# A change to a kernel

A Trainium2 kernel in raw Bass for eight cores. Each change is traced through the code before it is run; then its result is given, and at the end why.

## The inputs

From the reference program:

~~~python
kernel_name = 'mk_hybrid_d1_jaxref_1024_b73a17'
~~~

The reference program's inputs, by name, type and shape, before any split over the cores:

~~~text
L0_attn_a_inputs: float32 [8, 2048, 1024]
L0_attn_a_W_qkv: float32 [1024, 3072]
L0_attn_a_W_out: float32 [1024, 1024]
L0_attn_b_Wq: float32 [1024, 1024]
L0_attn_b_Wk: float32 [1024, 1024]
L0_attn_b_Wv: float32 [1024, 1024]
L0_attn_b_Wo: float32 [1024, 1024]
L0_attn_b_lq1: float32 [64]
L0_attn_b_lk1: float32 [64]
L0_attn_b_lq2: float32 [64]
L0_attn_b_lk2: float32 [64]
L0_attn_b_ln_g: float32 [128]
L0_attn_b_ln_b: float32 [128]
L0_ffn_w1: float32 [4096, 1024]
L0_ffn_conv_w: float32 [4096, 1, 3]
L0_ffn_conv_b: float32 [4096]
L0_ffn_w2: float32 [1024, 4096]
~~~

## The kernel

This version passes the check below. Parts that the changes do not touch are left out, as marked.

~~~python
import numpy as np
import ml_dtypes
from contextlib import ExitStack
import concourse.bass as bass
import concourse.mybir as mybir
from concourse.bass_utils import run_bass_kernel_spmd
F32 = mybir.dt.float32
BF16 = mybir.dt.bfloat16
FP8 = mybir.dt.float8e4
OP = mybir.AluOpType
AF = mybir.ActivationFunctionType
AX = mybir.AxisListType
NCORES = 8
NTOK = 2048
D = 1024
TT = NTOK // 128
DC = D // 128
DH = 4096
HC = DH // 128
TCH = 256
NTC = NTOK // TCH
NI = TCH // 128
LN_EPS = 1e-5
MAGIC = 12582912.0
LAM_INIT = float(0.8 - 0.6 * np.exp(-0.3 * 12))
ENGS = ("sync", "vector", "scalar", "tensor", "gpsimd")
def free_ap(t, off, dims):
    return bass.AP(t, off, [[t.ap().ap[0][0], 128]] + dims)
def rows_ap(t, rows, dims):
    return bass.AP(t, 0, [[t.ap().ap[0][0], rows]] + dims)
def barrier(eng, me, S, k):
    if me != "sync":
        eng.drain()
    eng.sem_inc(S["bar_" + me], 1)
    for o in ENGS:
        eng.wait_ge(S["bar_" + o], k)
PRING = 8
class Plan:
    def __init__(self, which):
        self.causal = which == "a"
        self.sizes = (4, 8, 12, 16) if self.causal else (16, 16, 16, 16)
        self.starts = [sum(self.sizes[:k]) for k in range(4)]
        self.hp = sum(self.sizes)
        self.steps = DC * self.hp
        self.pitch = 4 if self.causal else 6
        self.gw = 65 if self.causal else 129
        self.vst = 16 * 65 if self.causal else 8 * 129
        self.epi = (6, 14, 26, 42) if self.causal else (18, 34, 50, 66)
        self.otr = (8, 16, 28, 44) if self.causal else (28, 40, 56, 74)
        self.nrm, self.btr, self.bbc = (34, 35, 36) if self.causal else (49, 51, 53)
        self.small = 1 if self.causal else 0
        self.pv = {}
        for c in range(DC):
            for s0, nk in zip(self.starts, self.sizes):
                d = {4: 2, 8: 3}.get(nk, 4)
                for i in range(nk):
                    p = c * self.hp + s0 + 2 + d + i * (nk - d) // nk
                    self.pv.setdefault(p, []).append(c * self.hp + s0 + i)
    def step(self, n):
        c, o = divmod(n, self.hp)
        gr = max(k for k in range(4) if self.starts[k] <= o)
        i = o - self.starts[gr]
        if not self.causal:
            return c, gr, i, i, 0
        return (c, gr, i, 4 * gr + i, i) if i < 4 else (c, gr, i, i - 4, 0)
    def proj_at(self, p):
        c, o = divmod(p, self.hp)
        k, part = divmod(o, self.pitch)
        return (c + 1, k, part) if c < DC - 1 and k < 8 and part < 4 else None
    def group_at(self, p, table):
        for gr, o in enumerate(table):
            c, rest = divmod(p - o, self.hp)
            if rest == 0 and 0 <= c < DC:
                return 4 * c + gr
        return None
    def acc(self, h, qt):
        if self.causal:
            return h, qt * 65
        return (4 * h + qt) // 3, (4 * h + qt) % 3 * 129
    def wcasts(self, c):
        return 8 + 2 * (c + 1) if c < 2 else 16 + 2 * (c + 1)
def attn_sp(s, g, S, which, src, dst):
    P = Plan(which)
    dr, XIN, WST = g["dr"], g["AXIN"], g["WST"]
    xs, xd = dr[src].tensor, dr[dst].tensor
    wv, ww = (dr["wqkv"], 3 * D) if P.causal else (dr["wv"], D)
    wq, wk = (dr["wqkv"], dr["wqkv"]) if P.causal else (dr["wq"], dr["wk"])
    wo = dr["wouta"] if P.causal else dr["wo"]
    n_w = 0
    def xload(n):
        s.dma_start(XIN[:, (n % 4) * D:(n % 4 + 1) * D],
                    bass.AP(xs, (n % TT) * 128 * D, [[D, 128], [1, D]])
                    ).then_inc(S["ldx%d" % (n % 4)], 16)
    def wload(ap):
        nonlocal n_w
        if n_w >= 2:
            s.wait_ge(S["wcast"], n_w - 1)
        s.dma_start(WST[:, (n_w % 2) * D:(n_w % 2 + 1) * D], ap
                    ).then_inc(S["ldw%d" % (n_w % 2)], 16)
        n_w += 1
    def qk(c):
        for wt, woff in ((wq, 0), (wk, D if P.causal else 0)):
            wload(bass.AP(wt.tensor, woff + c * 128, [[ww, 128], [128 * ww, DC], [1, 128]]))
    for j in range(TT):
        if j >= 4:
            s.wait_ge(S["xn"], j - 3)
        xload(j)
        if j == 3:
            for d in range(DC):
                wload(bass.AP(wv.tensor, d * 128 * ww + (2 * D if P.causal else 0),
                              [[ww, 128], [1, D]]))
        if j == 5:
            qk(0)
        if j == 8:
            qk(1)
    for d in range(DC):
        wload(bass.AP(wo.tensor, d * 128 * D, [[D, 128], [1, D]]))
    for c in range(2, DC):
        qk(c)
    s.wait_ge(S["xn"], TT)
    for j in range(4):
        xload(TT + j)
    for j in range(TT):
        s.wait_ge(S["oadd"], j + 1)
        s.dma_start(bass.AP(xd, j * 128 * D, [[D, 128], [1, D]]),
                    XIN[:, (j % 4) * D:(j % 4 + 1) * D]).then_inc(S["stx%d" % (j % 4)], 16)
        if 2 <= j and j + 2 < TT:
            s.wait_ge(S["stx%d" % ((j - 2) % 4)], 16 * ((j - 2) // 4 + 1))
            xload(TT + j + 2)
    for k in range(4):
        s.wait_ge(S["stx%d" % k], 16 * (TT // 4))
def attn_pe(t, g, S, which):
    P = Plan(which)
    XLNT, VB, OPR, WV, WQK, QT, KT, PR, SQ, CID, CIDF = (
        g[n] for n in ("XLNT", "VB", "OPR", "WV", "WQK", "QT", "KT", "PR", "SQ", "CID", "CIDF"))
    SC = (g["s0"], g["s1"])
    OB = [g[n] for n in (("o0a", "o1a") if P.causal else ("o0b", "o1b", "o2b"))]
    MB = (g["m0" + which], g["m1" + which])
    used = [0, 0]
    def take(b):
        if used[b]:
            t.wait_ge(S["mev%d" % b], used[b])
        used[b] += 1
    def xtr(j):
        t.wait_ge(S["xn"], j + 1)
        if j >= 2:
            t.wait_ge(S["xcol"], j - 1)
        for d in range(DC):
            i = t.transpose(g["xt%d" % (j % 2)][:, d * 128:(d + 1) * 128],
                            g["XB"][:, (j % 2) * D + d * 128:(j % 2) * D + (d + 1) * 128], CID[:])
        i.then_inc(S["xtr"], 1)
    def vproj(j):
# ... lines 153 to 155 left out
        for half in range(2):
            for d in range(DC):
                if j == 0 and half == 0:
                    t.wait_ge(S["wcast"], d + 1)
                i = t.matmul(SC[j % 2][:, half * 512:(half + 1) * 512],
                             XLNT[:, d * NTOK + j * 128:d * NTOK + (j + 1) * 128],
                             WV[:, d * D + half * 512:d * D + (half + 1) * 512],
                             start=(d == 0), stop=(d == DC - 1))
        i.then_inc(S["vproj"], 1)
    def proj(c, k, part):
        tc, w0 = k // 2, (c % 2) * 2 * D + (k % 2) * D
        if part == 0:
            t.wait_ge(S["wcast"], P.wcasts(c))
            take(0)
        for d in (2 * part, 2 * part + 1):
            i = t.matmul(MB[0][:, 0:512], WQK[:, w0 + d * 128:w0 + (d + 1) * 128],
                         XLNT[:, d * NTOK + tc * 512:d * NTOK + (tc + 1) * 512],
                         start=(d == 0), stop=(d == DC - 1))
        if part == 3:
            i.then_inc(S["proj"], 1)
    def norms(c):
        t.wait_ge(S["sq"], 8 * (c + 1))
        take(P.small)
        for k in range(8):
            for q in range(4):
                n = (k % 2) * 16 + k // 2 * 4 + q
                i = t.matmul(MB[P.small][:, 2 * n:2 * n + 2],
                             SQ[:, k * 512 + q * 128:k * 512 + (q + 1) * 128],
                             g["CHALF"][:], start=True, stop=True)
        i.then_inc(S["nrm"], 1)
    def bound_rows(c):
        t.wait_ge(S["nmax"], c + 1)
        take(P.small)
        for k in range(2):
            i = t.transpose(MB[P.small][0:2, k * 128:(k + 1) * 128],
                            g["LC"][:, 16 + 2 * k:18 + 2 * k], CIDF[:])
        i.then_inc(S["btr"], 1)
    def bound_all(c):
        t.wait_ge(S["bdiag"], c + 1)
        take(P.small)
        t.matmul(MB[P.small][:, 0:2], g["ONES"][0:2, :], g["LC"][0:2, 24:26],
                 start=True, stop=True).then_inc(S["bbc"], 1)
    def scores(n):
        c, gr, i, kt, r = P.step(n)
        if n >= 2:
            t.wait_ge(S["exp"], n - 1)
        else:
            t.wait_ge(S["vev"], TT)
        sc, b = SC[n % 2], (c % 2) * NTOK
        for h in range(2):
            mm = t.matmul(sc[:, h * 512 + r * 128:(h + 1) * 512],
                          KT[h * 64:(h + 1) * 64, b + kt * 128:b + (kt + 1) * 128],
                          QT[h * 64:(h + 1) * 64, b + gr * 512 + r * 128:b + (gr + 1) * 512],
                          start=True, stop=True, tile_position=(h * 64, 0))
        mm.then_inc(S["score"], 1)
    def pv(n):
        c, gr, i, kt, r = P.step(n)
        if i == 0:
            if 4 * c + gr:
                t.wait_ge(S["ofree"], 4 * c + gr)
            else:
                t.wait_ge(S["xcol"], TT)
        t.wait_ge(S["exp"], n + 1)
        if P.causal and i < 4:
            t.wait_ge(S["mask"], (4 * c + gr) * 4 + i + 1)
        seen = set()
        for h in range(2):
            for qt in range(r, 4):
                bank, col = P.acc(h, qt)
                v0 = kt * P.vst + ((2 * c + h) if P.causal else c) * P.gw
                mm = t.matmul(OB[bank][:, col:col + P.gw],
                              PR[:, (n % PRING) * 1024 + h * 512 + qt * 128:
                                 (n % PRING) * 1024 + h * 512 + (qt + 1) * 128],
                              VB[:, v0:v0 + P.gw],
                              start=(i == 0 and bank not in seen), stop=False,
                              skip_group_check=True)
                seen.add(bank)
        mm.then_inc(S["pv"], 1)
    def otr(G):
        t.wait_ge(S["onorm"], G + 1)
        take(P.small)
        for qt in range(4):
            i = t.transpose(g["mt"][:, qt * 128:(qt + 1) * 128],
                            g["NB"][:, qt * 128:(qt + 1) * 128], CID[:])
        i.then_inc(S["otr"], 1)
    if not P.causal:
        t.wait_ge(S["lam"], 1)
        take(0)
        t.matmul(MB[0][:, 0:1], g["CONESF"][0:1, :], g["SR2"][0:1, 133:134],
                 start=True, stop=True).then_inc(S["lambc"], 1)
    xtr(0)
    xtr(1)
    for j in range(TT):
        vproj(j)
        if j + 2 < TT:
            xtr(j + 2)
        if j % 4 == 3:
            for k in (j // 2 - 1, j // 2):
                for part in range(4):
                    proj(0, k, part)
    norms(0)
    bound_rows(0)
    bound_all(0)
    for p in range(P.steps + 12):
        if p < P.steps:
            scores(p)
        for n in P.pv.get(p, ()):
            pv(n)
        pj = P.proj_at(p)
        if pj:
            proj(*pj)
        c, o = divmod(p, P.hp)
        if c < DC - 1:
            if o == P.nrm:
                norms(c + 1)
            if o == P.btr:
                bound_rows(c + 1)
            if o == P.bbc:
                bound_all(c + 1)
        G = P.group_at(p, P.otr)
        if G is not None:
            otr(G)
    t.wait_ge(S["wcast"], 3 * DC + 8)
    t.wait_ge(S["exp"], P.steps)
    for j in range(TT):
        t.wait_ge(S["epi"], 4 * (DC - 1) + j // 4 + 1)
        if j >= 2:
            t.wait_ge(S["oadd"], j - 1)
        for half in range(2):
            for c in range(DC):
                i = t.matmul(SC[j % 2][:, half * 512:(half + 1) * 512],
                             OPR[:, c * NTOK + j * 128:c * NTOK + (j + 1) * 128],
                             WV[:, c * D + half * 512:c * D + (half + 1) * 512],
                             start=(c == 0), stop=(c == DC - 1))
        i.then_inc(S["oproj"], 1)
def attn_act(s, g, S, which):
    P = Plan(which)
    VB, PR, LC = g["VB"], g["PR"], g["LC"]
    SC = (g["s0"], g["s1"])
    def xln(j):
        s.wait_ge(S["xrs"], j + 1)
        if j >= 2:
            s.wait_ge(S["xtr"], j - 1)
        s.activation(g["XB"][:, (j % 2) * D:(j % 2 + 1) * D],
                     g["AXIN"][:, (j % 4) * D:(j % 4 + 1) * D], AF.Identity,
                     scale=g["RS"][:, j % 2:j % 2 + 1],
                     bias=g["RS"][:, 2 + j % 2:3 + j % 2]).then_inc(S["xn"], 1)
    def vev(j):
        s.wait_ge(S["vproj"], j + 1)
        s.activation(free_ap(VB, j * P.vst + 1, [[P.gw, 1024 // (P.gw - 1)], [1, P.gw - 1]]),
                     SC[j % 2][:], AF.Copy).then_inc(S["vev"], 1)
# ... lines 307 to 316 left out
    for n in range(P.steps):
        c, gr, i, kt, r = P.step(n)
        if n % P.hp == 0:
            s.wait_ge(S["bias"], c + 1)
        s.wait_ge(S["score"], n + 1)
        if n >= PRING:
            s.wait_ge(S["pv"], n - PRING + 1)
        w = [[512, 2], [1, 512 - r * 128]]
        s.activation(free_ap(PR, (n % PRING) * 1024 + r * 128, w),
                     free_ap(SC[n % 2], r * 128, w), AF.Exp, scale=0.125,
                     bias=LC[:, 28 + c % 2:29 + c % 2]).then_inc(S["exp"], 1)
def attn_pool(p_, g, S, which):
    P = Plan(which)
    WST, WV, WQK, LC, RS, SQ = (g[n] for n in ("WST", "WV", "WQK", "LC", "RS", "SQ"))
    n_w = n_ln = 0
    def cast(dst):
        nonlocal n_w
        p_.wait_ge(S["ldw%d" % (n_w % 2)], 16 * (n_w // 2 + 1))
        p_.tensor_copy(dst, WST[:, (n_w % 2) * D:(n_w % 2 + 1) * D]).then_inc(S["wcast"], 1)
        n_w += 1
    def qk(c):
        if c >= 2:
            p_.wait_ge(S["proj"], 8 * (c - 1))
        for k in range(2):
            w0 = (c % 2) * 2 * D + k * D
            cast(WQK[:, w0:w0 + D])
    def xrs(j):
        p_.wait_ge(S["xvar"], j + 1)
        if j >= 2:
            p_.wait_ge(S["xn"], j - 1)
        b = j % 2
        p_.tensor_tensor(RS[:, b:b + 1], RS[:, 4 + b:5 + b], RS[:, 8:9], OP.pow
                         ).then_inc(S["xpow"], 1)
        p_.wait_ge(S["xpow"], j + 1)
        p_.tensor_tensor(RS[:, 2 + b:3 + b], RS[:, 6 + b:7 + b], RS[:, b:b + 1], OP.mult
                         ).then_inc(S["xrs"], 1)
    def squares(c, k):
        p_.wait_ge(S["pjev"], 8 * c + k + 1)
        if c:
            p_.wait_ge(S["nrm"], c)
        src = g["QT" if k % 2 == 0 else "KT"]
        o = (c % 2) * NTOK + k // 2 * 512
        p_.tensor_tensor(SQ[:, k * 512:(k + 1) * 512], src[:, o:o + 512], src[:, o:o + 512],
                         OP.mult).then_inc(S["sq"], 1)
    def bias(c):
        p_.wait_ge(S["bmax"], c + 1)
        p_.tensor_tensor(LC[:, 27:28], LC[:, 26:27], RS[:, 9:10], OP.pow).then_inc(S["bpow"], 1)
        p_.wait_ge(S["bpow"], c + 1)
        p_.tensor_scalar(LC[:, 28 + c % 2:29 + c % 2], LC[:, 27:28], -0.125, None, OP.mult
                         ).then_inc(S["bias"], 1)
    def headln(G):
        p_.wait_ge(S["ovar"], G + 1)
        p_.tensor_tensor(LC[:, 40:44], LC[:, 36:40], free_ap(RS, 8, [[0, 4], [1, 1]]), OP.pow
                         ).then_inc(S["opow"], 1)
        p_.wait_ge(S["opow"], G + 1)
        p_.tensor_tensor(LC[:, 44:48], free_ap(LC, 32, [[1, 4]]), LC[:, 40:44], OP.mult
                         ).then_inc(S["ors"], 1)
    for j in range(TT):
        xrs(j)
        if j == 2:
            for d in range(DC):
                cast(WV[:, d * D:(d + 1) * D])
        if j == 5:
            qk(0)
        if j == 8:
            qk(1)
    for k in range(8):
        squares(0, k)
    bias(0)
    for p in range(P.steps + 12):
        pj = P.proj_at(p)
        c, o = divmod(p, P.hp)
        if pj and pj[2] == 3:
            squares(pj[0], pj[1])
        if c == 0 and o % P.pitch == 0 and o // P.pitch < DC:
            d = o // P.pitch
            if d == 0:
                p_.wait_ge(S["vproj"], TT)
            cast(WV[:, d * D:(d + 1) * D])
        if c + 2 < DC and o == 7 * P.pitch + 4:
            qk(c + 2)
        if c < DC - 1 and o == P.bbc + 1:
            bias(c + 1)
        if not P.causal:
            G = P.group_at(p, [e + 2 for e in P.epi])
            if G is not None:
                headln(G)
def attn_dve(v, g, S, which):
    P = Plan(which)
    XLNT, VB, OPR, QT, KT, PR, LC, RS, XIN, F = (
        g[n] for n in ("XLNT", "VB", "OPR", "QT", "KT", "PR", "LC", "RS", "AXIN", "FSC"))
    SC = (g["s0"], g["s1"])
    OB = [g[n] for n in (("o0a", "o1a") if P.causal else ("o0b", "o1b", "o2b"))]
    MB = (g["m0" + which], g["m1" + which])
    U, NB = g["AU"], g["NB"]
    def xstat(j):
# ... lines 413 to 425 left out
    def xcol(j):
        v.wait_ge(S["xtr"], j + 1)
        v.tensor_copy(free_ap(XLNT, j * 128, [[NTOK, DC], [1, 128]]),
                      free_ap(g["xt%d" % (j % 2)], 0, [[128, DC], [1, 128]])
                      ).then_inc(S["xcol"], 1)
    def pjev(c, k):
        v.wait_ge(S["proj"], 8 * c + k + 1)
        dst = QT if k % 2 == 0 else KT
        o = (c % 2) * NTOK + k // 2 * 512
        v.tensor_copy(dst[:, o:o + 512], MB[0][:, 0:512])
        v.drain().then_inc(S["pjev"], 1)
        v.sem_inc(S["mev0"], 1)
    def nmax(c):
        v.wait_ge(S["nrm"], c + 1)
        v.tensor_reduce(LC[:, 16:20], free_ap(MB[P.small], 0, [[32, 2], [1, 2], [2, 16]]),
                        AX.X, OP.max)
        v.drain().then_inc(S["nmax"], 1)
        v.sem_inc(S["mev%d" % P.small], 1)
    def bdiag(c):
        v.wait_ge(S["btr"], c + 1)
        v.tensor_reduce(LC[0:2, 20:22], rows_ap(MB[P.small], 2, [[128, 2], [1, 128]]), AX.X, OP.max)
        v.drain()
        v.tensor_tensor(LC[0:2, 22:23], LC[0:2, 20:21], LC[0:2, 21:22], OP.mult)
        v.drain()
        v.tensor_scalar(LC[0:2, 24:26], g["CIDF"][0:2, 0:2], LC[0:2, 22:23], None, OP.mult)
        v.drain().then_inc(S["bdiag"], 1)
        v.sem_inc(S["mev%d" % P.small], 1)
    def bmax(c):
        v.wait_ge(S["bbc"], c + 1)
        v.tensor_reduce(LC[:, 26:27], MB[P.small][:, 0:2], AX.X, OP.max)
        v.drain().then_inc(S["bmax"], 1)
        v.sem_inc(S["mev%d" % P.small], 1)
    def mask(n):
        c, gr, i, kt, r = P.step(n)
        if i >= 4:
            return
        v.wait_ge(S["exp"], n + 1)
        w = free_ap(PR, (n % PRING) * 1024 + r * 128, [[512, 2], [1, 128]])
        v.tensor_tensor(w, w, free_ap(g["TRI"], 0, [[0, 2], [1, 128]]), OP.mult
                        ).then_inc(S["mask"], 1)
    def sums_a(G):
        v.wait_ge(S["pv"], (G // 4) * P.hp + P.starts[G % 4] + P.sizes[G % 4])
        for h in range(2):
            v.reciprocal(LC[:, 4 * h:4 * h + 4], free_ap(OB[h], 0, [[65, 4], [1, 1]]))
        v.drain()
        if G:
            v.wait_ge(S["otr"], G)
        for h in range(2):
            v.tensor_tensor(free_ap(NB, h * 64, [[128, 4], [1, 64]]),
                            free_ap(OB[h], 1, [[65, 4], [1, 64]]),
                            free_ap(LC, 4 * h, [[1, 4], [0, 64]]), OP.mult)
        v.drain().then_inc(S["onorm"], 1)
        v.sem_inc(S["ofree"], 1)
    def sums_b(G):
        v.wait_ge(S["pv"], 16 * (G + 1))
        v.reciprocal(LC[:, 0:3], free_ap(OB[0], 0, [[129, 3], [1, 1]]))
        v.reciprocal(LC[:, 3:6], free_ap(OB[1], 0, [[129, 3], [1, 1]]))
        v.reciprocal(LC[:, 6:8], free_ap(OB[2], 0, [[129, 2], [1, 1]]))
        v.drain()
        v.tensor_scalar(LC[:, 8:12], LC[:, 4:8], g["LAMN"][:, 0:1], None, OP.mult)
        v.tensor_tensor(free_ap(U, 0, [[128, 3], [1, 128]]),
                        free_ap(OB[0], 1, [[129, 3], [1, 128]]),
                        free_ap(LC, 0, [[1, 3], [0, 128]]), OP.mult)
        v.tensor_scalar(U[:, 384:512], OB[1][:, 1:129], LC[:, 3:4], None, OP.mult)
        v.drain()
        for qt in range(4):
            bank, col = P.acc(1, qt)
            u = U[:, qt * 128:(qt + 1) * 128]
            v.scalar_tensor_tensor(u, OB[bank][:, col + 1:col + 129], LC[:, 8 + qt:9 + qt], u,
                                   OP.mult, OP.add)
        v.drain().then_inc(S["ofree"], 1)
    def stats_b(G):
        for qt in range(4):
            v.bn_stats(F[:, 14 + 6 * qt:20 + 6 * qt], U[:, qt * 128:(qt + 1) * 128])
        v.drain()
        for qt in range(4):
            v.bn_aggr(F[:, 38 + 2 * qt:40 + 2 * qt], F[:, 14 + 6 * qt:20 + 6 * qt])
        v.drain()
        v.tensor_scalar(LC[:, 32:36], free_ap(F, 38, [[2, 4], [1, 1]]), -1.0, None, OP.mult)
        v.tensor_scalar(LC[:, 36:40], free_ap(F, 39, [[2, 4], [1, 1]]), LN_EPS, None, OP.add)
        v.drain().then_inc(S["ovar"], 1)
    def norm_b(G):
        v.wait_ge(S["ors"], G + 1)
        if G:
            v.wait_ge(S["otr"], G)
        for qt in range(4):
            v.tensor_scalar(NB[:, qt * 128:(qt + 1) * 128], U[:, qt * 128:(qt + 1) * 128],
                            LC[:, 40 + qt:41 + qt], LC[:, 44 + qt:45 + qt], OP.mult, OP.add)
        v.drain().then_inc(S["onorm"], 1)
    def epi(G):
        v.wait_ge(S["otr"], G + 1)
        c, gr = divmod(G, 4)
        dst = OPR[:, c * NTOK + gr * 512:c * NTOK + (gr + 1) * 512]
        if P.causal:
            v.tensor_copy(dst, g["mt"][:, 0:512])
        else:
            v.tensor_scalar(dst, g["mt"][:, 0:512], g["LNC"][:, 0:1], g["LNC"][:, 1:2],
                            OP.mult, OP.add)
        v.drain().then_inc(S["epi"], 1)
        v.sem_inc(S["mev%d" % P.small], 1)
    xstat(0)
    xstat(1)
# ... lines 528 to 546 left out
    for j in range(TT):
        if j + 3 < TT:
            xstat(j + 3)
        if j + 1 < TT:
            xcol(j + 1)
        if j % 4 == 3:
            for k in (j // 2 - 1, j // 2):
                pjev(0, k)
    nmax(0)
    bdiag(0)
    bmax(0)
    for p in range(P.steps + 12):
        c, o = divmod(p, P.hp)
        if P.causal and 1 <= p <= P.steps:
            mask(p - 1)
        pj = P.proj_at(p)
        if pj and pj[2] == 3:
            pjev(pj[0], pj[1])
        if c < DC - 1 and o == P.nrm:
            nmax(c + 1)
        G = P.group_at(p, P.epi)
        if G is not None:
            if P.causal:
                sums_a(G)
            else:
                sums_b(G)
        if not P.causal:
            G = P.group_at(p, [e + 1 for e in P.epi])
            if G is not None:
                stats_b(G)
        if c < DC - 1 and o == P.btr:
            bdiag(c + 1)
        if not P.causal:
            G = P.group_at(p, [e + 3 for e in P.epi])
            if G is not None:
                norm_b(G)
        if c < DC - 1 and o == P.bbc:
            bmax(c + 1)
        G = P.group_at(p, P.otr)
        if G is not None:
            epi(G)
    for j in range(TT):
        v.wait_ge(S["oproj"], j + 1)
        v.wait_ge(S["ldx%d" % (j % 4)], 16 * ((TT + j) // 4 + 1))
        x = XIN[:, (j % 4) * D:(j % 4 + 1) * D]
        v.tensor_tensor(x, SC[j % 2][:], x, OP.add).then_inc(S["oadd"], 1)
NABS = 16
WCOL = DH * D // 128 // NABS
def weight_tiles():
    out = []
    for wi in range(2):
        rows, cols = (DH, D) if wi == 0 else (D, DH)
        for r in range(rows // 128):
            for s_ in range(cols // 1024):
                out.append((wi, r * 128 * cols + s_ * 1024, cols, r, s_))
    return out
def wprep_sp(s, g, S):
# ... lines 604 to 619 left out
def wprep_act(s, g, S):
    WIN, WB = g["WIN"], g["WB"]
# ... lines 622 to 626 left out
    for n in range(len(weight_tiles())):
# ... lines 628 to 630 left out
        s.activation(WB[:, (n % 2) * 1024:(n % 2 + 1) * 1024],
                     WIN[:, (n % 8) * 1024:(n % 8 + 1) * 1024], AF.Copy,
                     bias=-MAGIC).then_inc(S["wtern"], 1)
def wprep_dve(v, g, S):
    WIN, ACC, SR2, PERS, PSS = (g[n] for n in ("WIN", "ACC", "SR2", "PERS", "w_s"))
    for n in range(0, 2 * NABS, 2):
        v.wait_ge(S["ldabs%d" % (n % 4)], 16 * (n // 4 + 1))
        v.tensor_reduce(ACC[:, n:n + 1], WIN[:, (n % 4) * WCOL:(n % 4 + 1) * WCOL],
                        AX.X, OP.add, apply_absolute_value=True).then_inc(S["wabs_v"], 1)
    v.wait_ge(S["wabs_s"], NABS)
    v.drain()
# ... lines 642 to 658 left out
    tiles = weight_tiles()
    for n in range(len(tiles) + 2):
        if n < len(tiles):
# ... lines 662 to 665 left out
            v.drain()
            v.tensor_scalar(w, w, -1.0, MAGIC, OP.max, OP.add).then_inc(S["wround"], 1)
        k = n - 2
        if k >= 0:
# ... lines 670 to 675 left out
            v.tensor_copy(dst, free_ap(g["w_t%d" % (k % 4)], 0, [[128, 8], [1, 128]]),
                          saturate=False).then_inc(S["wev"], 1)
def wprep_pe(t, g, S):
    PSS, SR2 = g["w_s"], g["SR2"]
    t.wait_ge(S["wacc"], 1)
    t.matmul(PSS[0:1, 0:2], g["CONESCOL"][:], g["ACC"][:, 32:34],
             start=True, stop=True).then_inc(S["wsum"], 1)
    t.wait_ge(S["wscale"], 1)
    t.matmul(PSS[:, 8:12], g["CONESF"][0:1, :], SR2[0:1, 2:6],
             start=True, stop=True).then_inc(S["wbc"], 1)
    for n in range(len(weight_tiles())):
        t.wait_ge(S["wtern"], n + 1)
# ... lines 688 to 694 left out
LAG = 10
RING = 48
QRING = 16
NS = NTC * HC
XW = TCH + 2
POS = NS + HC + LAG
def prelude_at(s):
    j = 2 * (s // 32) + 3 + (s % 32) // 16
    return j if s < NS and j < TT else None
# ... lines 704 to 706 left out
    def xin(j):
        if j >= 2:
            s.wait_ge(S["xn"], j - 1)
        s.dma_start(X[:, (j % 2) * D:(j % 2 + 1) * D],
                    bass.AP(xs, j * 128 * D, [[D, 128], [1, D]])).then_inc(S["ldx%d" % (j % 2)], 16)
# ... lines 712 to 752 left out
def ffn_pe(t, g, S, reload):
    W1T, W2T, XQT, HQ = g["W1T"], g["W2T"], g["XQT"], g["HQ"]
    def xtr(j):
        t.wait_ge(S["xq"], j + 1)
        if j:
            t.wait_ge(S["xcol"], j)
        for c in range(DC):
            i = t.transpose(g["f_t"][:, c * 128:(c + 1) * 128],
                            g["XQ"][:, (j % 2) * D + c * 128:(j % 2) * D + (c + 1) * 128],
                            g["CID"][:])
        i.then_inc(S["xtr"], 1)
    def first(n):
        i, ch = n // HC, n % HC
        if ch == 0:
            t.wait_ge(S["xcol"], min(TT, 2 * i + 3))
            t.wait_ge(S["xpad"], 2 if i == NTC - 1 else 1)
        if reload and i == 0 and ch % 8 == 0:
# ... lines 770 to 773 left out
        for d in range(DC):
            mm = t.matmul(g["f_h%d" % (n % 2)][:, 0:XW],
                          W1T[:, d * DH + ch * 128:d * DH + (ch + 1) * 128],
                          XQT[:, x0 + d * XW:x0 + (d + 1) * XW],
                          start=(d == 0), stop=(d == DC - 1))
        mm.then_inc(S["h"], 1)
    def second(m):
        i, ch = m // HC, m % HC
# ... lines 782 to 793 left out
        if ch == HC - 1:
            mm.then_inc(S["y"], 1)
        elif m % 4 == 3:
            mm.then_inc(S["hqfree"], 1)
    xtr(0)
    xtr(1)
    xtr(2)
    for p in range(POS):
# ... lines 802 to 812 left out
        if 0 <= i < NTC and p % HC == 3:
            t.wait_ge(S["hmax"], i + 1)
            for k in range(NI):
                mm = t.transpose(g["f_s"][:, k * 128:(k + 1) * 128],
                                 g["AM"][:, k * 128:(k + 1) * 128], g["CIDF"][:])
            mm.then_inc(S["hmaxt"], 1)
        if 0 <= i < NTC and p % HC == 5:
            t.wait_ge(S["hdiag"], i + 1)
            mm = t.matmul(g["f_s"][:, 256:512], g["ONES"][:], g["DG"][:],
                          start=True, stop=True)
            mm.then_inc(S["hbc"], 1)
def ffn_act(s, g, S):
    XIN, XN, XQT, HS = g["XIN"], g["XN"], g["XQT"], g["HS"]
    CW, CB = g["CONVP"], g["CONVB"]
    def xln(j):
        s.wait_ge(S["xrs"], j + 1)
        if j >= 2:
            s.wait_ge(S["xq"], j - 1)
        s.activation(XN[:, (j % 2) * D:(j % 2 + 1) * D], XIN[:, (j % 2) * D:(j % 2 + 1) * D],
                     AF.Identity, scale=g["RS"][:, j % 2:j % 2 + 1],
                     bias=g["RS"][:, 2 + j % 2:3 + j % 2]).then_inc(S["xn"], 1)
    def xev(j):
        i = j // 2
# ... lines 836 to 853 left out
    for p in range(NS + HC):
        if p < NS:
            s.wait_ge(S["h"], p + 1)
            s.activation(g["T0"][:, (p % 2) * TCH:(p % 2 + 1) * TCH],
                         g["f_h%d" % (p % 2)][:, 0:TCH], AF.Identity,
                         scale=CW[:, (p % HC) * 3:(p % HC) * 3 + 1],
                         bias=CB[:, p % HC:p % HC + 1]).then_inc(S["tap0"], 1)
        n = p - 1
        if 0 <= n < NS:
# ... lines 863 to 868 left out
            if n % 4 == 3:
                G = n // 4
# ... lines 871 to 887 left out
def ffn_pool(p_, g, S):
    HS, RS = g["HS"], g["RS"]
    p_.memset(free_ap(g["XQT"], 0, [[XW, DC], [1, 1]]), 0.0).then_inc(S["xpad"], 1)
    def xrs(j):
        p_.wait_ge(S["xvar"], j + 1)
        if j >= 2:
            p_.wait_ge(S["xn"], j - 1)
        b = j % 2
        p_.tensor_tensor(RS[:, b:b + 1], RS[:, 4 + b:5 + b], RS[:, 8:9], OP.pow
                         ).then_inc(S["xpow"], 1)
        p_.wait_ge(S["xpow"], j + 1)
        p_.tensor_tensor(RS[:, 2 + b:3 + b], RS[:, 6 + b:7 + b], RS[:, b:b + 1], OP.mult
                         ).then_inc(S["xrs"], 1)
    for j in range(3):
        xrs(j)
    for p in range(POS):
# ... lines 904 to 910 left out
        G = (p - HC - LAG + 3) // 4
# ... lines 912 to 920 left out
def ffn_dve(v, g, S):
    XIN, XN, HS, HQ, F, RS = (g[n] for n in ("XIN", "XN", "HS", "HQ", "FSC", "RS"))
    CW, AM, U, T0 = g["CONVP"], g["AM"], g["U"], g["T0"]
# ... lines 924 to 936 left out
    def xscale(j):
        b = j % 2
        v.wait_ge(S["xn"], j + 1)
        v.tensor_reduce(F[:, 16:17], XN[:, b * D:(b + 1) * D], AX.X, OP.max,
                        apply_absolute_value=True)
        v.drain()
        v.tensor_scalar(F[:, 18 + b:19 + b], F[:, 16:17], 1e-5, 1.0 / 127, OP.max, OP.mult)
        v.drain()
        v.reciprocal(F[:, 20 + b:21 + b], F[:, 18 + b:19 + b])
        v.drain()
    def xround(j):
        b = j % 2
        if j >= 2:
            v.wait_ge(S["xtr"], j - 1)
        x = XN[:, b * D:(b + 1) * D]
        v.tensor_scalar(x, x, F[:, 20 + b:21 + b], MAGIC, OP.mult, OP.add)
        v.drain()
        v.tensor_scalar(g["XQ"][:, b * D:(b + 1) * D], x, MAGIC, F[:, 18 + b:19 + b],
                        OP.subtract, OP.mult).then_inc(S["xq"], 1)
# ... lines 956 to 960 left out
    for p in range(POS + 1):
# ... lines 962 to 985 left out
        if p % 4 == 1 and p > 1 and (p - 5) // 4 < NS // 4:
            G = (p - 5) // 4
# ... lines 988 to 1015 left out
        G = (p - HC - LAG + 2) // 4
        if p >= HC + LAG - 2 and (p - HC - LAG + 2) % 4 == 0 and G < NS // 4:
            v.wait_ge(S["hm"], G + 1)
            if G >= 4:
                done = G - 3
                v.wait_ge(S["hqfree"], done - done // 8)
                if done // 8:
                    v.wait_ge(S["y"], done // 8)
            h0, q0 = (4 * G % RING) * TCH, (4 * G % QRING) * TCH
            v.tensor_scalar(HQ[:, q0:q0 + 1024], HS[:, h0:h0 + 1024], MAGIC, MAGIC,
# ... lines 1026 to 1033 left out
ATTN_SEMS = ["ldx0", "ldx1", "ldx2", "ldx3", "ldw0", "ldw1", "stx0", "stx1", "stx2", "stx3",
# ... lines 1035 to 1038 left out
FFN_SEMS = ["ldx0", "ldx1", "ldw1_0", "ldw1_1", "ldw1_2", "ldw1_3", "ldw2_0", "ldw2_1",
# ... lines 1040 to 1043 left out
WPREP_SEMS = ["ldabs0", "ldabs1", "ldabs2", "ldabs3", "ldw0", "ldw1", "ldw2", "ldw3", "ldw4",
              "ldw5", "ldw6", "ldw7", "wabs_v", "wabs_s", "wacc", "wsum", "wscale", "wbc",
              "wround", "wtern", "wtr", "wev"]
def build_nc():
    nc = bass.Bass("TRN2", target_bir_lowering=False)
    dr = {}
    def din(name, shape, dt=F32):
        dr[name] = nc.dram_tensor(name, shape, dt, kind="ExternalInput").ap()
# ... lines 1052 to 1063 left out
    dr["out"] = nc.dram_tensor("out", [NTOK, D], F32, kind="ExternalOutput").ap()
    for nm in ("xa", "xb", "xc"):
        dr[nm] = nc.dram_tensor(nm, [NTOK, D], F32, kind="Internal").ap()
    dr["w1q"] = nc.dram_tensor("w1q", [128, DC * DH], FP8, kind="Internal").ap()
    dr["w2q"] = nc.dram_tensor("w2q", [128, HC * D], FP8, kind="Internal").ap()
    with ExitStack() as stack:
        E = stack.enter_context
        def sems(prefix, names):
            return {n: E(nc.semaphore(prefix + n)) for n in names}
        SB_ = sems("", ["bar_" + e for e in ENGS])
# ... lines 1074 to 1077 left out
        def sb(st, name, cols, dt=F32, rows=128):
            g[name] = st.enter_context(nc.sbuf_tensor(name, [rows, cols], dt))
        sb(stack, "CID", 128, BF16); sb(stack, "CIDF", 128)
# ... lines 1081 to 1086 left out
        def ps(st, name, cols, dt=F32):
            g[name] = st.enter_context(nc.psum_tensor(name, [128, cols], dt))
        def ffn_tiles():
            with ExitStack() as st:
# ... lines 1091 to 1101 left out
                sb(st, "T0", 2 * TCH); sb(st, "U", 2 * TCH); sb(st, "SB", 2 * TCH)
                sb(st, "DG", TCH)
                for k in range(2):
                    ps(st, "f_h%d" % k, 512)
                for k in range(4):
                    ps(st, "f_y%d" % k, 512)
                ps(st, "f_t", 1024, BF16); ps(st, "f_s", 512)
        def attn_tiles():
            with ExitStack() as st:
                sb(st, "XLNT", DC * NTOK, BF16); sb(st, "VB", 16 * 1040, BF16)
                sb(st, "OPR", DC * NTOK, BF16)
                sb(st, "QT", 2 * NTOK, BF16); sb(st, "KT", 2 * NTOK, BF16)
                sb(st, "PR", PRING * 1024, BF16); sb(st, "SQ", 8 * 512, BF16)
                sb(st, "WV", DC * D, BF16); sb(st, "WQK", 4 * D, BF16); sb(st, "WST", 2 * D)
                sb(st, "AXIN", 4 * D); sb(st, "XB", 2 * D, BF16)
                sb(st, "AU", 512); sb(st, "NB", 512, BF16); sb(st, "LC", 48)
                ps(st, "s0", 1024); ps(st, "s1", 1024)
                for names, dt in ((("o0a", "o1a", "m0a", "m1a"), F32),
                                  (("o0b", "o1b", "o2b", "m0b"), F32),
                                  (("xt0", "xt1", "xt2", "mt"), BF16)):
                    with ExitStack() as pst:
                        for nm in names:
                            ps(pst, nm, 512 if dt == F32 else 1024, dt)
                g["m1b"] = g["m0b"]
        attn_tiles()
        ffn_tiles()
        consts = (("cid", "CID"), ("cidf", "CIDF"), ("chalf", "CHALF"),
                  ("conesf", "CONESF"), ("conescol", "CONESCOL"), ("lqk", "LQK"),
                  ("convw", "CONVP"), ("convb", "CONVB"))
        n_in = 16 * (len(consts) + 3)
        with nc.Block() as block:
            @block.sync
# ... lines 1134 to 1177 left out
            def _(s):
                barrier(s, "scalar", SB_, 1)
                attn_act(s, g, SA, "a")
                barrier(s, "scalar", SB_, 2)
                wprep_act(s, g, SW)
                barrier(s, "scalar", SB_, 3)
                ffn_act(s, g, SF1)
                barrier(s, "scalar", SB_, 4)
                attn_act(s, g, SA, "b")
                barrier(s, "scalar", SB_, 5)
                ffn_act(s, g, SF2)
                barrier(s, "scalar", SB_, 6)
            @block.tensor
            def _(t):
                barrier(t, "tensor", SB_, 1)
                attn_pe(t, g, SA, "a")
                barrier(t, "tensor", SB_, 2)
                wprep_pe(t, g, SW)
                barrier(t, "tensor", SB_, 3)
                ffn_pe(t, g, SF1, False)
                barrier(t, "tensor", SB_, 4)
                attn_pe(t, g, SA, "b")
                barrier(t, "tensor", SB_, 5)
                ffn_pe(t, g, SF2, True)
                barrier(t, "tensor", SB_, 6)
            @block.gpsimd
            def _(p):
                barrier(p, "gpsimd", SB_, 1)
                attn_pool(p, g, SA, "a")
                barrier(p, "gpsimd", SB_, 2)
                barrier(p, "gpsimd", SB_, 3)
                ffn_pool(p, g, SF1)
                barrier(p, "gpsimd", SB_, 4)
                attn_pool(p, g, SA, "b")
                barrier(p, "gpsimd", SB_, 5)
                ffn_pool(p, g, SF2)
                barrier(p, "gpsimd", SB_, 6)
    return nc
_CACHED = {}
def _constants():
    cid = np.eye(128, dtype=ml_dtypes.bfloat16)
    cidf = np.eye(128, dtype=np.float32)
    cmask = np.zeros((128, 896), dtype=ml_dtypes.bfloat16)
    for i in range(128):
        cmask[i, 384 + i:896] = 1.0
    chalf = np.zeros((128, 2), dtype=ml_dtypes.bfloat16)
    chalf[0:64, 0] = 1.0
    chalf[64:128, 1] = 1.0
    conesf = np.ones((1, 128), dtype=np.float32)
    conescol = np.ones((128, 1), dtype=np.float32)
    return cid, cidf, cmask, chalf, conesf, conescol
# ... lines 1229 to 1259 left out
~~~

## The check

Each version is built for the chip and then run in the instruction-level simulator with its race detector on. The run must end, and the outputs must be finite and agree with the reference within bounds. A version can fail by a data race, a semaphore race, a deadlock, NaN or inf, wrong values, a read of memory that it has not written, or a refusal by the build. The simulator fills memory that was never written with NaN and refuses most reads of bytes that still belong to an earlier tile.

## Change 1, to the kernel above

~~~diff
--- before.py
+++ after.py
@@ -42,20 +42,14 @@
         self.starts = [sum(self.sizes[:k]) for k in range(4)]
         self.hp = sum(self.sizes)
         self.steps = DC * self.hp
-        self.pitch = 4 if self.causal else 6
         self.gw = 65 if self.causal else 129
         self.vst = 16 * 65 if self.causal else 8 * 129
-        self.epi = (6, 14, 26, 42) if self.causal else (18, 34, 50, 66)
-        self.otr = (8, 16, 28, 44) if self.causal else (28, 40, 56, 74)
-        self.nrm, self.btr, self.bbc = (34, 35, 36) if self.causal else (49, 51, 53)
         self.small = 1 if self.causal else 0
-        self.pv = {}
-        for c in range(DC):
-            for s0, nk in zip(self.starts, self.sizes):
-                d = {4: 2, 8: 3}.get(nk, 4)
-                for i in range(nk):
-                    p = c * self.hp + s0 + 2 + d + i * (nk - d) // nk
-                    self.pv.setdefault(p, []).append(c * self.hp + s0 + i)
+        self.pe = [[] for _ in range(self.steps + 40)]
+        self.dve, self.pool = [], []
+        self.place()
+        self.dve.sort()
+        self.pool.sort()
     def step(self, n):
         c, o = divmod(n, self.hp)
         gr = max(k for k in range(4) if self.starts[k] <= o)
@@ -63,22 +57,120 @@
         if not self.causal:
             return c, gr, i, i, 0
         return (c, gr, i, 4 * gr + i, i) if i < 4 else (c, gr, i, i - 4, 0)
-    def proj_at(self, p):
-        c, o = divmod(p, self.hp)
-        k, part = divmod(o, self.pitch)
-        return (c + 1, k, part) if c < DC - 1 and k < 8 and part < 4 else None
-    def group_at(self, p, table):
-        for gr, o in enumerate(table):
-            c, rest = divmod(p - o, self.hp)
-            if rest == 0 and 0 <= c < DC:
-                return 4 * c + gr
-        return None
     def acc(self, h, qt):
         if self.causal:
             return h, qt * 65
         return (4 * h + qt) // 3, (4 * h + qt) % 3 * 129
     def wcasts(self, c):
         return 8 + 2 * (c + 1) if c < 2 else 16 + 2 * (c + 1)
+    def place(self):
+        t, done = 0, []
+        bank = [0, 0]
+        n_pv, opened, last = 0, 0, {}
+        tiles = nrm = btr = bbc = None
+        otr = []
+        for p in range(self.steps + 40):
+            if p >= self.steps and n_pv == self.steps and not otr:
+                break
+            c, o = divmod(p, self.hp)
+            if p < self.steps:
+                r = self.step(p)[4]
+                if p >= 2:
+                    t = max(t, done[p - 2])
+                t += 110 + (4 - r) * 56
+                done.append(max(t + 100, done[-1] if done else 0) + 260 + (4 - r) * 214)
+                if o == 0 and c < DC - 1:
+                    tiles, nrm = [(c + 1, k, d) for k in range(8) for d in range(8)], None
+            end = done[p] - 480 if p < self.steps else t + 1000
+            while True:
+                ready = False
+                if n_pv < min(p - 1, self.steps):
+                    cc, gr, i, kt, r = self.step(n_pv)
+                    mask = 500 if self.causal and i < 4 else 0
+                    ready = t >= done[n_pv] + 100 + mask and t >= opened
+                    cost = 2 * (4 - r) * 56
+                    must = n_pv <= p - 6
+                    if must or (ready and t + cost <= end):
+                        t = max(t, done[n_pv] + 100 + mask, opened) + cost
+                        self.pe[p].append(("pv", n_pv))
+                        n_pv += 1
+                        if i == self.sizes[gr] - 1:
+                            G = 4 * cc + gr
+                            if self.causal:
+                                self.dve.append((t, "sums", G))
+                                opened = t + 1700
+                                otr.append((t + 2600, G))
+                            else:
+                                self.dve += [(t, "sums", G), (t + 3200, "stats", G),
+                                             (t + 8000, "norm", G)]
+                                self.pool.append((t + 5800, "headln", G))
+                                opened = t + 3300
+                                otr.append((t + 10000, G))
+                        continue
+                if otr and t >= otr[0][0] and t >= bank[self.small] and (t + 330 <= end) and not (
+                        self.small == 0 and tiles and tiles[0][2]):
+                    G = otr.pop(0)[1]
+                    t += 330
+                    self.pe[p].append(("otr", G))
+                    self.dve.append((t, "epi", G))
+                    bank[self.small] = t + 1300
+                    continue
+                late = tiles and 64 - len(tiles) < 64 * (o + 1) // (self.hp - 10)
+                if tiles and (late or t + 265 <= end) and (tiles[0][2] or t >= bank[0]):
+                    cn, k, d = tiles.pop(0)
+                    t += 265
+                    self.pe[p].append(("mm", cn, k, d))
+                    if d == 7:
+                        self.dve.append((t, "pjev", cn, k))
+                        self.pool.append((t + 800, "sq", cn, k))
+                        bank[0] = t + 1300
+                        if k == 7:
+                            nrm = (t + 2600, cn)
+                    continue
+                b = self.small
+                if nrm and t >= nrm[0] and t >= bank[b]:
+                    t += 2000
+                    self.pe[p].append(("nrm", nrm[1]))
+                    self.dve.append((t, "nmax", nrm[1]))
+                    btr, nrm, bank[b] = (t + 1300, nrm[1]), None, t + 1300
+                    continue
+                if btr and t >= btr[0] and t >= bank[b]:
+                    t += 200
+                    self.pe[p].append(("btr", btr[1]))
+                    self.dve.append((t, "bdiag", btr[1]))
+                    bbc, btr, bank[b] = (t + 1500, btr[1]), None, t + 1500
+                    continue
+                if bbc and t >= bbc[0] and t >= bank[b]:
+                    t += 150
+                    self.pe[p].append(("bbc", bbc[1]))
+                    self.dve.append((t, "bmax", bbc[1]))
+                    self.pool.append((t + 700, "bias", bbc[1]))
+                    bbc, bank[b] = None, t + 1300
+                    continue
+                if p < self.steps and o == self.hp - 1 and (tiles or nrm or btr or bbc):
+                    waits = [x[0] for x in (nrm, btr, bbc) if x] + [bank[0], bank[b]]
+                    t = end = max([t + 300] + waits) + 300
+                    end += 2000
+                    continue
+                if p >= self.steps:
+                    if n_pv < self.steps:
+                        t = max(t, opened, done[n_pv] + 700)
+                    elif otr:
+                        t = max(t, otr[0][0], bank[self.small])
+                    end = t + 1000
+                    if n_pv == self.steps and not otr:
+                        break
+                    if n_pv < self.steps and n_pv >= p - 1:
+                        break
+                    continue
+                break
+            if self.causal and p < self.steps and self.step(p)[2] < 4:
+                self.dve.append((done[p], "mask", p))
+            if p < self.steps:
+                if c == 0 and o % 4 == 1 and o // 4 < DC:
+                    self.pool.append((t, "wo", o // 4))
+                if o == 34 and c + 2 < DC:
+                    self.pool.append((t, "qk", c + 2))
 def attn_sp(s, g, S, which, src, dst):
     P = Plan(which)
     dr, XIN, WST = g["dr"], g["AXIN"], g["WST"]
@@ -162,16 +254,15 @@
                              WV[:, d * D + half * 512:d * D + (half + 1) * 512],
                              start=(d == 0), stop=(d == DC - 1))
         i.then_inc(S["vproj"], 1)
-    def proj(c, k, part):
+    def proj(c, k, d):
         tc, w0 = k // 2, (c % 2) * 2 * D + (k % 2) * D
-        if part == 0:
+        if d == 0:
             t.wait_ge(S["wcast"], P.wcasts(c))
             take(0)
-        for d in (2 * part, 2 * part + 1):
-            i = t.matmul(MB[0][:, 0:512], WQK[:, w0 + d * 128:w0 + (d + 1) * 128],
-                         XLNT[:, d * NTOK + tc * 512:d * NTOK + (tc + 1) * 512],
-                         start=(d == 0), stop=(d == DC - 1))
-        if part == 3:
+        i = t.matmul(MB[0][:, 0:512], WQK[:, w0 + d * 128:w0 + (d + 1) * 128],
+                     XLNT[:, d * NTOK + tc * 512:d * NTOK + (tc + 1) * 512],
+                     start=(d == 0), stop=(d == DC - 1))
+        if d == DC - 1:
             i.then_inc(S["proj"], 1)
     def norms(c):
         t.wait_ge(S["sq"], 8 * (c + 1))
@@ -236,7 +327,8 @@
         take(P.small)
         for qt in range(4):
             i = t.transpose(g["mt"][:, qt * 128:(qt + 1) * 128],
-                            g["NB"][:, qt * 128:(qt + 1) * 128], CID[:])
+                            g["NB"][:, G % 2 * 512 + qt * 128:G % 2 * 512 + (qt + 1) * 128],
+                            CID[:])
         i.then_inc(S["otr"], 1)
     if not P.causal:
         t.wait_ge(S["lam"], 1)
@@ -251,30 +343,27 @@
             xtr(j + 2)
         if j % 4 == 3:
             for k in (j // 2 - 1, j // 2):
-                for part in range(4):
-                    proj(0, k, part)
+                for d in range(DC):
+                    proj(0, k, d)
     norms(0)
     bound_rows(0)
     bound_all(0)
-    for p in range(P.steps + 12):
+    for p in range(len(P.pe)):
         if p < P.steps:
             scores(p)
-        for n in P.pv.get(p, ()):
-            pv(n)
-        pj = P.proj_at(p)
-        if pj:
-            proj(*pj)
-        c, o = divmod(p, P.hp)
-        if c < DC - 1:
-            if o == P.nrm:
-                norms(c + 1)
-            if o == P.btr:
-                bound_rows(c + 1)
-            if o == P.bbc:
-                bound_all(c + 1)
-        G = P.group_at(p, P.otr)
-        if G is not None:
-            otr(G)
+        for kind, *w in P.pe[p]:
+            if kind == "pv":
+                pv(*w)
+            elif kind == "mm":
+                proj(*w)
+            elif kind == "otr":
+                otr(*w)
+            elif kind == "nrm":
+                norms(*w)
+            elif kind == "btr":
+                bound_rows(*w)
+            else:
+                bound_all(*w)
     t.wait_ge(S["wcast"], 3 * DC + 8)
     t.wait_ge(S["exp"], P.steps)
     for j in range(TT):
@@ -383,24 +472,19 @@
     for k in range(8):
         squares(0, k)
     bias(0)
-    for p in range(P.steps + 12):
-        pj = P.proj_at(p)
-        c, o = divmod(p, P.hp)
-        if pj and pj[2] == 3:
-            squares(pj[0], pj[1])
-        if c == 0 and o % P.pitch == 0 and o // P.pitch < DC:
-            d = o // P.pitch
-            if d == 0:
+    for _, kind, *w in P.pool:
+        if kind == "sq":
+            squares(*w)
+        elif kind == "headln":
+            headln(*w)
+        elif kind == "bias":
+            bias(*w)
+        elif kind == "qk":
+            qk(*w)
+        else:
+            if w[0] == 0:
                 p_.wait_ge(S["vproj"], TT)
-            cast(WV[:, d * D:(d + 1) * D])
-        if c + 2 < DC and o == 7 * P.pitch + 4:
-            qk(c + 2)
-        if c < DC - 1 and o == P.bbc + 1:
-            bias(c + 1)
-        if not P.causal:
-            G = P.group_at(p, [e + 2 for e in P.epi])
-            if G is not None:
-                headln(G)
+            cast(WV[:, w[0] * D:(w[0] + 1) * D])
 def attn_dve(v, g, S, which):
     P = Plan(which)
     XLNT, VB, OPR, QT, KT, PR, LC, RS, XIN, F = (
@@ -456,9 +540,7 @@
         v.drain().then_inc(S["bmax"], 1)
         v.sem_inc(S["mev%d" % P.small], 1)
     def mask(n):
-        c, gr, i, kt, r = P.step(n)
-        if i >= 4:
-            return
+        r = P.step(n)[4]
         v.wait_ge(S["exp"], n + 1)
         w = free_ap(PR, (n % PRING) * 1024 + r * 128, [[512, 2], [1, 128]])
         v.tensor_tensor(w, w, free_ap(g["TRI"], 0, [[0, 2], [1, 128]]), OP.mult
@@ -468,10 +550,10 @@
         for h in range(2):
             v.reciprocal(LC[:, 4 * h:4 * h + 4], free_ap(OB[h], 0, [[65, 4], [1, 1]]))
         v.drain()
-        if G:
-            v.wait_ge(S["otr"], G)
+        if G >= 2:
+            v.wait_ge(S["otr"], G - 1)
         for h in range(2):
-            v.tensor_tensor(free_ap(NB, h * 64, [[128, 4], [1, 64]]),
+            v.tensor_tensor(free_ap(NB, G % 2 * 512 + h * 64, [[128, 4], [1, 64]]),
                             free_ap(OB[h], 1, [[65, 4], [1, 64]]),
                             free_ap(LC, 4 * h, [[1, 4], [0, 64]]), OP.mult)
         v.drain().then_inc(S["onorm"], 1)
@@ -506,10 +588,11 @@
         v.drain().then_inc(S["ovar"], 1)
     def norm_b(G):
         v.wait_ge(S["ors"], G + 1)
-        if G:
-            v.wait_ge(S["otr"], G)
+        if G >= 2:
+            v.wait_ge(S["otr"], G - 1)
         for qt in range(4):
-            v.tensor_scalar(NB[:, qt * 128:(qt + 1) * 128], U[:, qt * 128:(qt + 1) * 128],
+            n0 = G % 2 * 512 + qt * 128
+            v.tensor_scalar(NB[:, n0:n0 + 128], U[:, qt * 128:(qt + 1) * 128],
                             LC[:, 40 + qt:41 + qt], LC[:, 44 + qt:45 + qt], OP.mult, OP.add)
         v.drain().then_inc(S["onorm"], 1)
     def epi(G):
@@ -555,36 +638,28 @@
     nmax(0)
     bdiag(0)
     bmax(0)
-    for p in range(P.steps + 12):
-        c, o = divmod(p, P.hp)
-        if P.causal and 1 <= p <= P.steps:
-            mask(p - 1)
-        pj = P.proj_at(p)
-        if pj and pj[2] == 3:
-            pjev(pj[0], pj[1])
-        if c < DC - 1 and o == P.nrm:
-            nmax(c + 1)
-        G = P.group_at(p, P.epi)
-        if G is not None:
+    for _, kind, *w in P.dve:
+        if kind == "mask":
+            mask(*w)
+        elif kind == "pjev":
+            pjev(*w)
+        elif kind == "sums":
             if P.causal:
-                sums_a(G)
+                sums_a(*w)
             else:
-                sums_b(G)
-        if not P.causal:
-            G = P.group_at(p, [e + 1 for e in P.epi])
-            if G is not None:
-                stats_b(G)
-        if c < DC - 1 and o == P.btr:
-            bdiag(c + 1)
-        if not P.causal:
-            G = P.group_at(p, [e + 3 for e in P.epi])
-            if G is not None:
-                norm_b(G)
-        if c < DC - 1 and o == P.bbc:
-            bmax(c + 1)
-        G = P.group_at(p, P.otr)
-        if G is not None:
-            epi(G)
+                sums_b(*w)
+        elif kind == "stats":
+            stats_b(*w)
+        elif kind == "norm":
+            norm_b(*w)
+        elif kind == "epi":
+            epi(*w)
+        elif kind == "nmax":
+            nmax(*w)
+        elif kind == "bdiag":
+            bdiag(*w)
+        else:
+            bmax(*w)
     for j in range(TT):
         v.wait_ge(S["oproj"], j + 1)
         v.wait_ge(S["ldx%d" % (j % 4)], 16 * ((TT + j) // 4 + 1))
@@ -1114,7 +1189,7 @@
                 sb(st, "PR", PRING * 1024, BF16); sb(st, "SQ", 8 * 512, BF16)
                 sb(st, "WV", DC * D, BF16); sb(st, "WQK", 4 * D, BF16); sb(st, "WST", 2 * D)
                 sb(st, "AXIN", 4 * D); sb(st, "XB", 2 * D, BF16)
-                sb(st, "AU", 512); sb(st, "NB", 512, BF16); sb(st, "LC", 48)
+                sb(st, "AU", 512); sb(st, "NB", 1024, BF16); sb(st, "LC", 48)
                 ps(st, "s0", 1024); ps(st, "s1", 1024)
                 for names, dt in ((("o0a", "o1a", "m0a", "m1a"), F32),
                                   (("o0b", "o1b", "o2b", "m0b"), F32),
~~~

### Trace

1. Hunks in order.
   - `Plan.__init__`: drops the tables `epi`, `otr`, `nrm`, `pv`; adds the lists `pe`, `dve`, `pool`, filled by `place()`, with `dve` and `pool` sorted by time.
   - `place()`: a modelled timeline with PE time `t`, ACT finish `done[p]`, bank-free times `bank[0..1]`, and `opened` for the accumulators.
   - PE: `proj` goes per `d`; `otr` reads NB half `G % 2`; the main loop walks `P.pe`.
   - Pool and DVE walk their sorted lists.
   - `sums_a` and `norm_b` wait `otr >= G-1` and write NB half `G % 2`.
   - NB grows from 512 to 1024 bf16 columns.

2. Space. The attention tiles per partition are 32768+33280+32768+16384+16384+8192+16384+8192+8192+16384+4096+2048+2048+192 = 197312 bytes, 1024 more than before. The printed constants (CID 256, CIDF 512 and so on) are small, and the usable SBUF of about 208 KiB (212992) leaves about 15 KiB before them. The widths of some constants are left out, but 1 KiB of growth against that gap is not pressing.

3. Does `place()` end, and does it place everything? At `o == hp-1` with work left, `t = end = max([t + 300] + waits) + 300` passes every bank and ready time, so tiles, `nrm`, `btr` and `bbc` drain before the next head resets `tiles`. At the tail, `t = max(t, opened, done[n_pv] + 700)` with `end = t+1000` admits a pv (at most 448), and an `otr` (330) likewise. `self.step(p)` and `done[p]` are guarded by `p < self.steps`. Forty extra rows cover a lag of at most 6 plus the last groups.

4. Sort ties. Entries are `(t, str, ints)`, all comparable. Masks are keyed by `done[p]`, which strictly grows, so the count `(4*c+gr)*4+i+1` keeps its order. `wo` keys grow by at least 110+56 per step. The cast order wo 0..7 (o = 1..29) and then `qk(2)` at o = 34 matches the `attn_sp` load order.

5. Bank tokens. `take(b)` waits for all earlier evacuations of that bank. Can DVE meet two evacuations of one bank in the other order? Each use requires `t >= bank[b]`, set to the earlier `t + 1300` or more, so DVE keys of one bank follow PE order. In part b all uses share bank 0. An `otr` in the middle of a projection would wait for a `pjev` that comes later in PE order; `not (self.small == 0 and tiles and tiles[0][2])` forbids it, and `nrm` appears only once tiles are empty. The second and later matmuls of a tile take no token, and nothing else writes MB[0] between them.

6. `mt` reuse: `otr(G)` must not overwrite before `epi(G-1)` has read. `take(P.small)` counts that epi's `mev`, so it waits. Closed.

7. NB halves. `sums_a(G)` writes half G%2 after `otr >= G-1`, meaning groups 0..G-2 are transposed; group G-2 is the last reader of that half. For G = 2 it waits for 1, which is group 0. `otr(G)` waits `onorm >= G+1`, incremented on a drain. The same holds for `norm_b`.

8. Deadlock question. If every producer has an earlier modelled time than its consumer, and each queue is in modelled order, no cycle exists.
   - Mask → pv: pv starts at `done+600` or later, also under `must`.
   - pv → sums: key t, after the pv cost.
   - sums → next group's pv: `opened`, t+1700 or t+3300.
   - sums/norm → otr: t+2600, or t+10000 against the norm key t+8000.
   - otr → epi: t after 330.
   - stats t+3200 → headln t+5800 → norm t+8000.
   - pjev t → sq t+800 → nrm t+2600.
   - bbc → bias t+700, while the first exp of the next head finishes at least 334+100+1116 after.
   - exp(p) needs pv(p-8): `must` places pv up to p-6 in row p, so p-8 lies before scores(p).
   - `qk(c+2)` needs `proj >= 8*(c+1)`, which head c's start already has.

9. The one edge the model does not time is `sums_a(G)` or `norm_b(G)` needing `otr(G-2)`. If `otr` starved in part a, DVE would stop at sums(G) and PE at the next `ofree`. Part a: late tiles need about 2.13 per step over o < 30, so PE can be the slow side. Then with r = 0, `end` is T'+736, and pv 448 + otr 330 = 778 does not fit. Do other rows fit? A row with an r = 2 pv gives 224+330 = 554, and an r = 1 pv gives 336+330 = 666; both fit under r = 0 scores. While `opened` blocks pv, 330 alone fits.
   The tightest case is the previous head's last group: its last pv falls near o = 2..5, its otr is ready near o = 6, and it is needed before the last pv of group 1, near o = 13..17. The pv of n = 5 (r = 1) falls at o ≤ 11 and of n = 6 (r = 2) at o ≤ 12, both usually under r = 0 rows. Past o = 29 no tile is late and slack returns. An opportunity exists in each window by hand estimate, though the full timeline was not run.

10. The same edge in part b. PE load is about 334+448+1.19·265 = 1096 against 1116. After each projection bank 0 is held 1300, during which PE gains slack, and `otr` is tested before the next tile. From t(G-2)+10000 to t(G)+8000 lie about 34 µs, some four such gaps, plus the tile-free rows after o = 54. It looks safe.

11. U in part b: `sums_b(G+1)` must follow `norm_b(G)` on DVE. The last pvs of neighbouring groups lie at least about 10 steps of 1116 apart even with lag 6 against 2, over 11 µs, more than 8000. LC 32:48 is ordered by `ovar` and `ors`.

12. Scores of head c+1 have no direct wait on `pjev`. `norms(c+1)` waits `sq >= 8*(c+2)`, which follows every pjev, and step 3 places it before that head. The overwrite of a QT/KT slot follows proj(c+1), which comes after scores(c*hp) in PE order; the Trainium skill's TensorE page states that matmuls start and complete in program order, so the old head's reads are over.

13. SQ: squares of chunk c wait `nrm >= c`. The bias slot `28 + c%2`: bias(c+1) follows PE work after scores of head c that waited on exp, so head c-1 is finished. Accumulator banks: DVE reads after `pv`, PE restarts after `ofree`, incremented on or after a drain. No unordered bank access appears.

14. Weighing. No certain fault was found. The riskiest new access is the NB half reuse, closed by `if G >= 2: v.wait_ge(S["otr"], G - 1)`, with deadlock by a delayed `otr` as the remaining possibility; the rows that fit it in step 9 speak against that. The forecast is that the version passes.

Verdict before the run: it passes the check (chance of passing: 77 in 100).

### Result

The version passed the check. It also gave the right result on a Trainium2 chip.

## Why change 1 passed

A near version deadlocked:

~~~text
DeadlockException: Deadlock detected!
simulate(): machine quiescent with 5 timeline(s) still parked — deadlock:
  Core 0: DVE waits for PE, PE waits for DVE.
  Core 0: DVE is stuck at I-1207 (EventSemaphore, just before kernel.py:555): a_otr (Sem144) is 3 and must be >= 4. PE I-15935 (Matmult, kernel.py:329) would add 1, but comes 37 instructions after I-15898, where PE is stuck; 60 more instructions would add to it.
[cut]
~~~

From that version to this one:

~~~diff
--- before.py
+++ after.py
@@ -328,5 +328,6 @@
         for qt in range(4):
             i = t.transpose(g["mt"][:, qt * 128:(qt + 1) * 128],
-                            g["NB"][:, qt * 128:(qt + 1) * 128], CID[:])
+                            g["NB"][:, G % 2 * 512 + qt * 128:G % 2 * 512 + (qt + 1) * 128],
+                            CID[:])
         i.then_inc(S["otr"], 1)
     if not P.causal:
@@ -550,8 +551,8 @@
             v.reciprocal(LC[:, 4 * h:4 * h + 4], free_ap(OB[h], 0, [[65, 4], [1, 1]]))
         v.drain()
-        if G:
-            v.wait_ge(S["otr"], G)
+        if G >= 2:
+            v.wait_ge(S["otr"], G - 1)
         for h in range(2):
-            v.tensor_tensor(free_ap(NB, h * 64, [[128, 4], [1, 64]]),
+            v.tensor_tensor(free_ap(NB, G % 2 * 512 + h * 64, [[128, 4], [1, 64]]),
                             free_ap(OB[h], 1, [[65, 4], [1, 64]]),
                             free_ap(LC, 4 * h, [[1, 4], [0, 64]]), OP.mult)
@@ -588,8 +589,9 @@
     def norm_b(G):
         v.wait_ge(S["ors"], G + 1)
-        if G:
-            v.wait_ge(S["otr"], G)
+        if G >= 2:
+            v.wait_ge(S["otr"], G - 1)
         for qt in range(4):
-            v.tensor_scalar(NB[:, qt * 128:(qt + 1) * 128], U[:, qt * 128:(qt + 1) * 128],
+            n0 = G % 2 * 512 + qt * 128
+            v.tensor_scalar(NB[:, n0:n0 + 128], U[:, qt * 128:(qt + 1) * 128],
                             LC[:, 40 + qt:41 + qt], LC[:, 44 + qt:45 + qt], OP.mult, OP.add)
         v.drain().then_inc(S["onorm"], 1)
@@ -1188,5 +1190,5 @@
                 sb(st, "WV", DC * D, BF16); sb(st, "WQK", 4 * D, BF16); sb(st, "WST", 2 * D)
                 sb(st, "AXIN", 4 * D); sb(st, "XB", 2 * D, BF16)
-                sb(st, "AU", 512); sb(st, "NB", 512, BF16); sb(st, "LC", 48)
+                sb(st, "AU", 512); sb(st, "NB", 1024, BF16); sb(st, "LC", 48)
                 ps(st, "s0", 1024); ps(st, "s1", 1024)
                 for names, dt in ((("o0a", "o1a", "m0a", "m1a"), F32),
~~~

The place most likely to break is an edge that `place()` never times: DVE writes NB for group G, while PE transposes NB of an earlier group only when `otr` finds a gap. PE's next `pv` with `i == 0` waits on `ofree`, which in part a DVE adds after that NB write.

In the near version the wait was `v.wait_ge(S["otr"], G)`. Its message shows DVE stuck because `a_otr` "is 3 and must be >= 4". With that wait the value 4 means group 4 waiting for `otr(3)`. The supplying PE Matmult, at the `otr` transposes, "comes 37 instructions after I-15898, where PE is stuck". PE waits for DVE there; likely, not named by the message, at `ofree`. The schedule had put `otr(3)` behind a PE instruction that needed DVE past `sums_a(4)`.

The passing version has two NB halves, `G % 2 * 512`, and waits `if G >= 2: v.wait_ge(S["otr"], G - 1)`. Group 4 then needs only 3, the value already reached. The half it writes was last read by `otr(2)`, so the weaker wait still covers every reader. The rule comes from the code and the message: a queue may wait only for increments that the other queue issues before it waits for something that the first issues after this wait.

The trace in hindsight. The forecast was right, and step 9 decided it: it isolated the untimed edge, `otr(G-2)` before `sums_a(G)`, which is the edge the near version broke one group tighter. Step 7 gave the half reuse correctly. Step 3 holds in "`t = end = max([t + 300] + waits) + 300` passes every bank and ready time, so tiles, `nrm`, `btr` and `bbc` drain": that branch does not wait for `otr`, and `end += 2000` follows, but the four named do drain; so its words stand. Steps 9 and 10 rested on hand estimates of the modelled timeline, "usually under r = 0 rows" and "looks safe", not a full run of `place()`; the pass settles both for the simulator, and the chip run gave the right result.

To carry over. When fixed issue slots are replaced by a generated schedule, list each cross-engine wait the generator does not model, and check that the awaited instruction is always placed before the waiting engine's partner blocks; a second buffer half relaxes such a wait by one group.
